# A change to a kernel

A Trainium2 kernel in raw Bass. Each change is traced through the code before it is run; then its result is given, and at the end why.

## The inputs

From the reference program:

~~~python
kernel_name = 'mk_seq_preln_d1_jaxref_r8_9956cf'
_drawn_inputs = setup_inputs
def setup_inputs(seed: int=0):
    np.random.seed(seed)
    _w = jnp.asarray
    def _L0_attn_setup():
        import jax, jax.numpy as jnp
        import numpy as np
        NUM_HEADS = 16
        EPS = 1e-06
        def _split_heads(t, h):
            b, s, d = t.shape
            return t.reshape(b, s, h, d // h).transpose(0, 2, 1, 3)
        key = jax.random.key(seed)
        ks = jax.random.split(key, 6)
        b, s, d = (4, 512, 128)
        scale = 1.0 / np.sqrt(d)
        return {'x': jax.random.normal(ks[0], (b, s, d), dtype=jnp.float32), 'wq': jax.random.normal(ks[1], (d, d), dtype=jnp.float32) * scale, 'wk': jax.random.normal(ks[2], (d, d), dtype=jnp.float32) * scale, 'wv': jax.random.normal(ks[3], (d, d), dtype=jnp.float32) * scale, 'wo': jax.random.normal(ks[4], (d, d), dtype=jnp.float32) * scale, 'bo': jnp.zeros((d,), dtype=jnp.float32)}
    _L0_attn_in = _L0_attn_setup()
    def _L0_ffn_setup():
        import jax, jax.numpy as jnp
        import numpy as np
        D_MODEL = 128
        N_EXPERTS = 16
        TOP_K = 2
        EXPERT_DIM = 128
        SHARED_DIM = 256
        B, T = (2, 128)
        key = jax.random.key(seed)
        ks = jax.random.split(key, 7)
        std = 0.02
        return {'x': jax.random.normal(ks[0], (B, T, D_MODEL), dtype=jnp.float32), 'router_w': jax.random.normal(ks[1], (N_EXPERTS, D_MODEL), dtype=jnp.float32) * std, 'gate_up_w': jax.random.normal(ks[2], (N_EXPERTS, D_MODEL, 2 * EXPERT_DIM), dtype=jnp.float32) * std, 'down_w': jax.random.normal(ks[3], (N_EXPERTS, EXPERT_DIM, D_MODEL), dtype=jnp.float32) * std, 'shared_gate_w': jax.random.normal(ks[4], (SHARED_DIM, D_MODEL), dtype=jnp.float32) * std, 'shared_up_w': jax.random.normal(ks[5], (SHARED_DIM, D_MODEL), dtype=jnp.float32) * std, 'shared_down_w': jax.random.normal(ks[6], (D_MODEL, SHARED_DIM), dtype=jnp.float32) * std}
    _L0_ffn_in = _L0_ffn_setup()
    _d = {'L0_attn_x': _L0_attn_in['x'], 'L0_attn_wq': _L0_attn_in['wq'], 'L0_attn_wk': _L0_attn_in['wk'], 'L0_attn_wv': _L0_attn_in['wv'], 'L0_attn_wo': _L0_attn_in['wo'], 'L0_attn_bo': _L0_attn_in['bo'], 'L0_ffn_router_w': _L0_ffn_in['router_w'], 'L0_ffn_gate_up_w': _L0_ffn_in['gate_up_w'], 'L0_ffn_down_w': _L0_ffn_in['down_w'], 'L0_ffn_shared_gate_w': _L0_ffn_in['shared_gate_w'], 'L0_ffn_shared_up_w': _L0_ffn_in['shared_up_w'], 'L0_ffn_shared_down_w': _L0_ffn_in['shared_down_w']}
    _x0 = _d['L0_attn_x']
    _d['L0_attn_x'] = jax.random.normal(jax.random.fold_in(jax.random.key(seed), 1), (16, 256, 128), dtype=_x0.dtype)
    del _x0
    return _d
def setup_inputs(seed=0):
    import zlib
    import numpy as np
    out = dict(_drawn_inputs(seed))
    spreads = {'L0_attn_bo': (0.0, 0.1)}
    factors = {'L0_attn_wq': 3.425,
     'L0_ffn_router_w': 8.0,
     'L0_ffn_gate_up_w': 8.0,
     'L0_ffn_down_w': 8.0,
     'L0_ffn_shared_gate_w': 6.899,
     'L0_ffn_shared_up_w': 6.837,
     'L0_ffn_shared_down_w': 6.81}
    for name, (base, spread) in spreads.items():
        noise = np.random.default_rng([zlib.crc32(name.encode()), seed]).standard_normal(out[name].shape)
        drawn = base * np.exp(spread * noise) if base else spread * noise
        out[name] = jnp.asarray(drawn.astype(out[name].dtype))
    for name, factor in factors.items():
        out[name] = (out[name] * factor).astype(out[name].dtype)
    return out
~~~

## The kernel

This version passes the check below. Parts that the changes do not touch are left out, as marked.

~~~python
import concourse.bass as bass
from concourse import mybir
from contextlib import ExitStack
P = 128
D = 128
HEADS = 16
HD = D // HEADS
BATCHES, SEQ = 16, 256
TOKENS = BATCHES * SEQ
EXPERTS, TOP_K = 16, 2
EXP_DIM = 128
SHARED = 256
LN_EPS, ATT_EPS = 1e-5, 1e-6
QUAD = 4
QTOK = QUAD * P
NQ = TOKENS // QTOK
SPQ = QTOK // SEQ
RK = D + HEADS
REGION = TOKENS + P
REGION_BLOCKS = REGION // P
ROW = D + 2
SKIP = 1 << 20
PAIRS = TOP_K * TOKENS
MAX_BLOCKS = PAIRS // P + EXPERTS - 1
BODY = 16
TURNS = -(-MAX_BLOCKS // BODY)
# ... lines 27 to 34 stand in the diff
C_BASE = C_IOTA + EXPERTS
C_SLOT = C_BASE + EXPERTS
C_CUM = C_SLOT + 1
C_ALL = C_CUM + 2 * EXPERTS
W_Q, W_KV, W_O, W_R = 0, D, 3 * D, 4 * D
W_ALL = 4 * D + EXPERTS
F_GU = 0
F_DN = EXPERTS * 2 * EXP_DIM
F_SG = F_DN + EXPERTS * D
F_SU = F_SG + SHARED
F_SD = F_SU + SHARED
F_ALL = F_SD + SHARED // P * D
def preln_block(nc, x, w_att, bo, w_ffn, consts, tokid, out):
    F32, BF16 = mybir.dt.float32, mybir.dt.bfloat16
    U32, I32 = mybir.dt.uint32, mybir.dt.int32
# ... lines 50 to 52 left out
    with ExitStack() as ctx:
        def sb(name, shape, dt=F32):
            return ctx.enter_context(nc.sbuf_tensor(name, shape, dt))
# ... lines 56 to 61 left out
        res_v = results.rearrange("(k q b p j) c -> k q p b (j c)", k=TOP_K, b=SPQ, p=P, j=2)
        X = sb("X", [P, NQ * QTOK])
        X1 = sb("X1", [P, NQ * QTOK])
        ZT = sb("ZT", [P, NQ * QTOK])
# ... lines 66 to 68 left out
        TOK = sb("TOK", [P, NQ * QUAD * TOP_K], U32)
# ... lines 70 to 76 left out
        a_stat = sb("a_stat", [P, QUAD, 6])
        a_mv = sb("a_mv", [P, QUAD, 2])
        a_rs = sb("a_rs", [P, 6, QUAD])
# ... lines 80 to 87 left out
        V = sb("V", [P, 2, QUAD, D + 4])
# ... lines 89 to 93 left out
        c_stat = sb("c_stat", [P, QUAD, 6])
        c_mv = sb("c_mv", [P, QUAD, 2])
        c_rs = sb("c_rs", [P, 6, QUAD])
        Z = sb("Z", [P, 2, QUAD, TOP_K, ROW])
        zT = sb("zT", [P, QTOK])
        top = sb("top", [P, QUAD, 8])
        top_i = sb("top_i", [P, QUAD, 8], U32)
        onehot = sb("onehot", [P, QUAD, TOP_K, EXPERTS])
# ... lines 102 to 105 left out
        slot_k = sb("slot_k", [P, QUAD, TOP_K, EXPERTS])
        ROWS = sb("ROWS", [P, 2, QUAD, TOP_K], U32)
        gate_e = sb("gate_e", [P, QUAD, TOP_K])
        gate_1 = sb("gate_1", [P, QUAD, TOP_K])
        pad = sb("pad", [P, ROW])
        pad_at = sb("pad_at", [1, EXPERTS], I32)
        nb_a = sb("nb_a", [EXPERTS, P], I32)
        nb_b = sb("nb_b", [EXPERTS, P], I32)
        nb = sb("nb", [EXPERTS, P])
        before = sb("before", [P, EXPERTS])
        before_nb = sb("before_nb", [P, EXPERTS])
        blk = sb("blk", [P, 8])
        table_f = sb("table_f", [P, 2])
        table_b = sb("table_b", [1, LEAD + P], I32)
        table_e = sb("table_e", [1, LEAD + P], I32)
        XS = sb("XS", [P, BODY, ROW])
        Y = sb("Y", [P, BODY, D])
        xT = sb("xT", [P, 2, P])
# ... lines 124 to 131 stand in the diff
        pQ = pb("pQ", [P, 512])
        pKVN = pb("pKVN", [P, QUAD, 256])
        pKV = pb("pKV", [P, 2, 256])
        pN = pb("pN", [P, QUAD, 256])
        pZ = pb("pZ", [P, 512])
        pO = pN[:, 0:2, :].rearrange("p a c -> p (a c)")
        pL = pZ[:, 0:QUAD * EXPERTS].rearrange("p (t e) -> p t e", e=EXPERTS)
        pR = pZ[:, 128:128 + QUAD * EXPERTS].rearrange("p (t e) -> p t e", e=EXPERTS)
        pX = pT[:, 0:P]
        pGU = [pQ, pZ]
        pHT = pKV[:, 0, 0:P]
        pY = pKVN[:, 0, 0:D]
        pSG = pKVN[:, 2:4, :].rearrange("p a c -> p (a c)")
        pSU = pN[:, 0:2, :].rearrange("p a c -> p (a c)")
        pSD = pN[:, 2, :]
        s_cn, s_wa, s_wf = sem("s_cn"), sem("s_wa"), sem("s_wf")
        waited = sem("waited")
        s_x = sem("s_x")
        s_ones, s_tri, s_bo, s_bo_all = sem("s_ones"), sem("s_tri"), sem("s_bo"), sem("s_bo_all")
        s_xb = sem("s_xb")
        a_stats, a_aggr, a_rstd, a_norm = sem("a_stats"), sem("a_aggr"), sem("a_rstd"), sem("a_norm")
        a_ln, a_y, a_n1, a_n2 = sem("a_ln"), sem("a_y"), sem("a_n1"), sem("a_n2")
        a_shift = sem("a_shift")
        c_ln, c_y, c_n1, c_n2 = sem("c_ln"), sem("c_y"), sem("c_n1"), sem("c_n2")
        a_T, a_xT, a_q, a_kv = sem("a_T"), sem("a_xT"), sem("a_q"), sem("a_kv")
        a_rk, a_ek, a_rq, a_eq, a_v = sem("a_rk"), sem("a_ek"), sem("a_rq"), sem("a_eq"), sem("a_v")
        a_kf, a_qf = sem("a_kf"), sem("a_qf")
        b_kv, b_mask1, b_mask, b_num = sem("b_kv"), sem("b_mask1"), sem("b_mask"), sem("b_num")
        b_den, b_rden, b_att = sem("b_den"), sem("b_rden"), sem("b_att")
        b_T, b_aT, b_wo = sem("b_T"), sem("b_aT"), sem("b_wo")
        c_x1, c_stats, c_aggr, c_rstd = sem("c_x1"), sem("c_stats"), sem("c_aggr"), sem("c_rstd")
        c_z, c_zdup, c_T, c_zT, c_zT2 = sem("c_z"), sem("c_zdup"), sem("c_T"), sem("c_zT"), sem("c_zT2")
        c_lg, c_top, c_idx = sem("c_lg"), sem("c_top"), sem("c_idx")
        c_oh, c_ch, c_rank, c_chq, c_cha = sem("c_oh"), sem("c_ch"), sem("c_rank"), sem("c_chq"), sem("c_cha")
        c_slot, c_slotk, c_rows = sem("c_slot"), sem("c_slotk"), sem("c_rows")
        c_ge, c_g1, c_pay = sem("c_ge"), sem("c_g1"), sem("c_pay")
# ... lines 168 to 175 left out
        h_gu, h_silu, h_h, h_d, h_add = sem("h_gu"), sem("h_silu"), sem("h_h"), sem("h_d"), sem("h_add")
        yl = [sem("yl0"), sem("yl1")]
        c_sum, c_out, s_out = sem("c_sum"), sem("c_out"), sem("s_out")
        def wait(eng, semaphore, count):
            if not isinstance(count, int) or count > 0:
                eng.wait_ge(semaphore, count)
        def quad(t, q):
            return t[:, bass.ds(q * QTOK, QTOK)]
        def steps(eng, step):
            for s in range(3):
                step(s, s % 2)
            with eng.Fori(0, 2) as it:
                for u in range(2):
                    step(it * 2 + (3 + u), (3 + u) % 2)
            for s in range(7, NQ + 2):
                step(s, s % 2)
        def wait_apart(eng, semaphore, count):
            eng.wait_ge(semaphore, count)
            eng.sem_inc(waited, 1)
        def has(s, lag):
            return not isinstance(s, int) or 0 <= s - lag < NQ
        def values(eng, row, start, count, most):
            return nc.values_load_multi_w_load_instructions(
                row[0:1, bass.ds(start, count)], engines=(eng.engine,), min_val=0, max_val=most,
                skip_runtime_bounds_check_because="the table is clamped where it is made")[1]
        def pads(eng, half):
            n = EXPERTS // 2
            for at in values(eng, pad_at, half * n, n, EXPERTS * REGION - P):
                eng.dma_start(routed[bass.ds(at, P), :], pad[:, :]).then_inc(t_pads, 16)
        block = ctx.enter_context(nc.Block())
        @block.sync
        def _(sp):
            sp.dma_start(quad(X, 0).rearrange("p (b f) -> p b f", b=SPQ), x_v[0]).then_inc(s_x, 16)
            sp.dma_start(bo_row[0:1, :], bo).then_inc(s_bo, 16)
            sp.wait_ge(s_x, 16)
            with sp.Fori(1, NQ) as q:
                sp.dma_start(quad(X, q).rearrange("p (b f) -> p b f", b=SPQ),
                             x_v[bass.ds(q, 1)].rearrange("o p b f -> (o p) b f")).then_inc(s_x, 16)
                wait_apart(sp, s_x, q * 16 + 16)
# ... lines 215 to 218 left out
            for s_ in scat:
                sp.wait_ge(s_, 16 * QUAD * TOP_K * NQ // 2)
            sp.wait_ge(t_table, 2)
            def load(it):
                at = values(sp, table_b, it * BODY + LEAD, BODY, EXPERTS * REGION_BLOCKS)
                for j in range(BODY):
                    wait(sp, ysc[j], it * 16)
                    sp.dma_start(XS[:, j, :], routed[bass.ds(at[j] * P, P), :]).then_inc(xs[j], 16)
            load(0)
            with sp.Fori(1, TURNS) as it:
                load(it)
            for s_ in ysc:
                sp.wait_ge(s_, 16 * TURNS)
            def load_y(q, par):
                for k in range(TOP_K):
                    sp.dma_start(YL[:, par, k, :].rearrange("p (b f) -> p b f", b=SPQ),
                                 res_v[k, bass.ds(q, 1)].rearrange("o p b f -> (o p) b f")
# ... lines 236 to 238 left out
            with sp.Fori(1, NQ // 2) as it:
                for par in range(2):
                    sp.wait_ge(c_sum, it * 2 + (par - 1))
                    load_y(it * 2 + par, par)
            sp.wait_ge(s_out, 16 * NQ)
        @block.gpsimd
        def _(pool):
            pool.wait_ge(s_bo_all, 2)
            bo_q = bo_all[:, :].unsqueeze(1).to_broadcast([P, QUAD, D])
            with pool.Fori(0, NQ) as q:
                pool.wait_ge(s_x, q * 16 + 16)
                nc.gpsimd.tensor_tensor(quad(X1, q).rearrange("p (t c) -> p t c", t=QUAD),
                                        quad(X, q).rearrange("p (t c) -> p t c", t=QUAD),
                                        bo_q, ALU.add).then_inc(s_xb, 1)
            def dispatch(q, par):
                pool.wait_ge(c_rows, q + 1)
                pool.wait_ge(c_pay, q + 1)
                wait_apart(pool, c_zdup, q + 1)
                for t in range(QUAD):
                    for k in range(TOP_K):
                        nc.gpsimd.indirect_dma_start(
                            routed, bass.IndirectOffsetOnAxis(ap=ROWS[:, par, t, k:k + 1], axis=0),
                            Z[:, par, t, k, :], None).then_inc(scat[par], 16)
            with pool.Fori(0, NQ // 2) as it:
                for par in range(2):
                    dispatch(it * 2 + par, par)
            with pool.Fori(0, TURNS) as it:
                for j in range(BODY):
                    wait_apart(pool, s_y, it * BODY + (j + 1))
                    nc.gpsimd.indirect_dma_start(
                        results, bass.IndirectOffsetOnAxis(ap=XS[:, j, D:D + 1].bitcast(U32), axis=0),
                        Y[:, j, :], None, bounds_check=PAIRS - 1, oob_is_err=False).then_inc(ysc[j], 16)
            with pool.Fori(0, NQ // 2) as it:
                for par in range(2):
                    pool.wait_ge(yl[par], it * 32 + 32)
                    nc.gpsimd.tensor_tensor(ysum[:, par, :], YL[:, par, 0, :], YL[:, par, 1, :],
                                            ALU.add).then_inc(c_sum, 1)
                    pool.wait_ge(c_out, it * 2 + (par + 1))
        @block.scalar
        def _(act):
            act.dma_start(CN[:, :], consts).then_inc(s_cn, 16)
            act.dma_start(WA[:, :], w_att).then_inc(s_wa, 16)
            act.dma_start(TOK[:, :], tokid).then_inc(s_cn, 16)
            act.dma_start(WF[:, :], w_ffn).then_inc(s_wf, 16)
            def rstd(mv, rs, aggr, ln, y, q):
                act.wait_ge(aggr, q + 1)
                nc.scalar.activation(rs[:, 0, :], mv[:, :, 1], ACT.Ln, bias=eps[:, 0:1]).then_inc(ln, 1)
                act.wait_ge(ln, q + 1)
                nc.scalar.activation(rs[:, 1, :], rs[:, 0, :], ACT.Exp, scale=-0.5).then_inc(y, 1)
            act.preload_act_table_set("natural_log_exp_and_others")
            rstd(a_mv, a_rs, a_aggr, a_ln, a_y, 0)
            def norm1(q, par):
                act.wait_ge(a_shift, q + 1)
                wait(act, a_T, q - 1)
                for t in range(QUAD):
                    i = nc.scalar.activation(XN[:, par, t, :], X[:, bass.ds(q * QTOK + t * D, D)], ACT.Identity,
                                             bias=a_rs[:, 5, t:t + 1], scale=a_rs[:, 4, t:t + 1])
# ... lines 296 to 346 stand in the diff
                wait(act, s_h, n - 1)
                nc.scalar.activation(sg[:, j % 2, :], pGU[j % 2][:, 0:EXP_DIM], ACT.Silu).then_inc(s_silu, 1)
# ... lines 349 to 370 stand in the diff
                        scaled(n - 3, (j - 3) % BODY)
            body(0, True)
            with act.Fori(1, TURNS) as it:
                body(it, False)
# ... lines 375 to 384 stand in the diff
            nc.vector.memset(ones[:, :], 1.0)
            nc.vector.memset(chosen_all[:, :], 0.0)
            nc.vector.memset(table_e[0:1, 0:LEAD], 0).then_inc(t_table, 1)
            nc.vector.memset(eps[:, :], LN_EPS)
            nc.vector.memset(pad[:, :], 0.0).then_inc(t_pad, 1)
            nc.vector.memset(V[:, :, :, D:D + 1], 1.0).then_inc(s_ones, 1)
            dve.wait_ge(t_pad, 1)
            nc.vector.memset(pad[:, D:D + 1].bitcast(U32), SKIP).then_inc(s_ones, 1)
            dve.wait_ge(s_cn, 32)
# ... lines 394 to 429 stand in the diff
                                                c_mv[:, t, 0:1], c_rs[:, 4, t:t + 1], ALU.subtract, ALU.mult)
                i.then_inc(c_z, 1)
            def mask(q):
                dve.wait_ge(b_kv, q + 1)
                wait(dve, b_num, q)
                nc.vector.tensor_tensor(
                    KV[:, :, 0:D], pKV[:, :, 0:D],
                    CN[:, C_MASK:C_MASK + D].unsqueeze(1).to_broadcast([P, SPQ, D]), ALU.mult).then_inc(b_mask1, 1)
                nc.vector.tensor_tensor(
                    KV[:, :, D:RK], pKV[:, :, D:D + 1].to_broadcast([P, SPQ, HEADS]),
                    CN[:, C_MASK + D:C_MASK + RK].unsqueeze(1).to_broadcast([P, SPQ, HEADS]),
                    ALU.mult).then_inc(b_mask, 1)
            def attend(q):
                dve.wait_ge(b_num, q + 1)
                nc.vector.tensor_scalar(den[:, :, :], pN[:, :, D:RK], ATT_EPS, None, ALU.add).then_inc(b_den, 1)
                dve.wait_ge(b_den, q + 1)
                nc.vector.reciprocal(rden[:, :, :], den[:, :, :]).then_inc(b_rden, 1)
                dve.wait_ge(b_rden, q + 1)
                wait(dve, b_T, q)
                nc.vector.tensor_tensor(
# ... lines 450 to 459 stand in the diff
                                               ALU.add, ALU.max).then_inc(a_kf, 1)
            def route(q, par):
                wait_apart(dve, c_lg, q + 1)
# ... lines 463 to 486 stand in the diff
                nc.vector.tensor_tensor(
                    slot[:, :, :], pR,
                    CN[:, C_BASE:C_BASE + EXPERTS].unsqueeze(1).to_broadcast([P, QUAD, EXPERTS]), ALU.add).then_inc(c_slot, 1)
                dve.wait_ge(c_chq, q + 1)
                nc.vector.tensor_tensor(chosen_all[:, :], chosen_all[:, :], chosen_q[:, :], ALU.add).then_inc(c_cha, 1)
                dve.wait_ge(c_slot, q + 1)
                nc.vector.tensor_tensor(slot_k[:, :, :, :], onehot[:, :, :, :],
                                        slot[:, :, :].unsqueeze(2).to_broadcast([P, QUAD, TOP_K, EXPERTS]),
                                        ALU.mult).then_inc(c_slotk, 1)
                dve.wait_ge(c_slotk, q + 1)
# ... lines 497 to 525 stand in the diff
                dve.wait_ge(s_Tx, n + 1)
                wait(dve, s_gu, n - 1)
                nc.vector.tensor_copy(xT[:, j % 2, :], pX).then_inc(s_xT, 1)
            def hidden(n, j):
                dve.wait_ge(s_silu, n + 1)
                wait(dve, s_Th, n - 1)
                nc.vector.tensor_tensor(h[:, j % 2, :], pGU[j % 2][:, EXP_DIM:2 * EXP_DIM], sg[:, j % 2, :],
                                        ALU.mult).then_inc(s_h, 1)
            def hidden_t(n, j):
# ... lines 535 to 544 stand in the diff
                nc.vector.tensor_tensor(x1, pSD, x1, ALU.add).then_inc(h_add, 1)
            dve.wait_ge(t_cnt, 1)
            cnt = pZ[0:EXPERTS, 0:P]
            nc.vector.tensor_scalar(nb_a[:, :], cnt, float(P - 1), None, ALU.add).then_inc(t_nba, 1)
            nc.vector.tensor_tensor(pad_at[0:1, :], pZ[0:1, 256:256 + EXPERTS], CN[0:1, C_BASE:C_BASE + EXPERTS],
                                    ALU.add).then_inc(t_pad, 1)
            dve.wait_ge(t_nba, 1)
# ... lines 552 to 558 stand in the diff
            slot_id = CN[:, C_SLOT:C_SLOT + 1]
            nc.vector.tensor_scalar(before[:, :], cum, slot_id, None, ALU.is_le).then_inc(t_v, 1)
            dve.wait_ge(t_v, 1)
            nc.vector.tensor_tensor(before_nb[:, :], before[:, :], nbs, ALU.mult).then_inc(t_v, 1)
            nc.vector.tensor_reduce(blk[:, 0:1], before[:, :], AX.X, ALU.add).then_inc(t_v, 1)
            dve.wait_ge(t_v, 3)
            nc.vector.tensor_reduce(blk[:, 1:2], before_nb[:, :], AX.X, ALU.add).then_inc(t_v, 1)
            nc.vector.tensor_scalar(blk[:, 2:3], blk[:, 0:1], float(REGION_BLOCKS), slot_id, ALU.mult, ALU.add).then_inc(t_v, 1)
            nc.vector.tensor_scalar(table_f[:, 1:2], blk[:, 0:1], float(EXPERTS - 1), None, ALU.min)
# ... lines 568 to 590 stand in the diff
                    if not (first and j < 2):
                        hidden_t(n - 2, (j - 2) % BODY)
            body(0, True)
            with dve.Fori(1, TURNS) as it:
                body(it, False)
# ... lines 596 to 607 stand in the diff
            pe.wait_ge(s_bo, 16)
            pe.wait_ge(s_cn, 32)
            pe.wait_ge(s_wa, 16)
            def step(s, par):
                par1 = 1 - par
                if has(s, 0):
                    pe.wait_ge(a_norm, s + 1)
                    wait(pe, b_aT, s - 1)
                    wait(pe, a_xT, s)
                    for t in range(QUAD):
                        i = nc.tensor.transpose(pT[:, t * P:(t + 1) * P], XN[:, par, t, :], ident)
                    i.then_inc(a_T, 1)
                if has(s, 1):
                    q = s - 1
                    pe.wait_ge(a_kf, q + 1)
                    pe.wait_ge(a_v, q + 1)
                    wait(pe, b_mask, q)
                    for b in range(SPQ):
                        for j in range(2):
                            i = nc.tensor.matmul(pKV[:, b, 0:D + 1], KF[:, par1, 2 * b + j, :],
                                                 V[:, par1, 2 * b + j, 0:D + 1], start=(j == 0), stop=(j == 1))
                    i.then_inc(b_kv, 1)
                if has(s, 0):
                    pe.wait_ge(a_xT, s + 1)
                    wait(pe, a_qf, s)
                    nc.tensor.matmul(pQ[:, :], WA[:, W_Q:W_Q + D], XNT[:, par, :], start=True, stop=True).then_inc(a_q, 1)
                if has(s, 1):
# ... lines 635 to 637 left out
                    wait(pe, b_att, q)
                    wait(pe, c_x1, q)
                    for t in range(QUAD):
                        i = nc.tensor.matmul(pN[:, t, 0:RK], QF[:, par1, t * P:(t + 1) * P], KV[:, t // 2, :],
                                             start=True, stop=True)
                    i.then_inc(b_num, 1)
                if has(s, 0):
                    wait(pe, a_kf, s)
                    wait(pe, a_v, s)
                    for t in range(QUAD):
                        i = nc.tensor.matmul(pKVN[:, t, :], XNT[:, par, t * P:(t + 1) * P], WA[:, W_KV:W_KV + 2 * D],
                                             start=True, stop=True)
                    i.then_inc(a_kv, 1)
                if has(s, 2):
                    q = s - 2
                    pe.wait_ge(c_z, q + 1)
                    wait(pe, c_slot, q)
                    for t in range(QUAD):
                        i = nc.tensor.transpose(pZ[:, t * P:(t + 1) * P], Z[:, par, t, 0, 0:D], ident)
                    i.then_inc(c_T, 1)
                if has(s, 1):
# ... lines 659 to 663 left out
                if has(s, 2):
                    q = s - 2
                    pe.wait_ge(c_zT, q + 1)
                    for t in range(QUAD):
                        i = nc.tensor.matmul(pL[:, t, :], zT[:, t * P:(t + 1) * P], WA[:, W_R:W_R + EXPERTS],
                                             start=True, stop=True)
                    i.then_inc(c_lg, 1)
                if has(s, 1):
# ... lines 672 to 677 left out
                if has(s, 2):
                    q = s - 2
                    pe.wait_ge(c_ch, q + 1)
                    wait(pe, c_cha, q)
# ... lines 682 to 692 left out
            def rows_t(n, it, j):
                pe.wait_ge(xs[j], it * 16 + 16)
                wait(pe, s_xT, n)
                nc.tensor.transpose(pX, XS[:, j, 0:D], ident).then_inc(s_Tx, 1)
            def gate_up(n, j, e):
                pe.wait_ge(s_xT, n + 1)
                wait(pe, s_h, n - 1)
                nc.tensor.matmul(pGU[j % 2][:, 0:2 * EXP_DIM], xT[:, j % 2, :],
                                 WF[:, bass.ds(e * (2 * EXP_DIM) + F_GU, 2 * EXP_DIM)], start=True, stop=True).then_inc(s_gu, 1)
            def hidden_t(n, j):
                pe.wait_ge(s_h, n + 1)
                wait(pe, s_hT, n)
                nc.tensor.transpose(pHT, h[:, j % 2, :], ident).then_inc(s_Th, 1)
            def down(n, j, e):
                pe.wait_ge(s_hT, n + 1)
                wait(pe, s_y, n)
                nc.tensor.matmul(pY, hT[:, j % 2, :], WF[:, bass.ds(e * D + F_DN, D)], start=True, stop=True).then_inc(s_D, 1)
            def shared_gu(i):
                wait(pe, h_h, i)
                zt = ZT[:, bass.ds(i * HALF, HALF)]
                for f in range(2):
# ... lines 714 to 736 stand in the diff
                    if not (first and j < 2):
                        hidden_t(n - 2, (j - 2) % BODY)
                    if not (first and j < 3):
                        down(n - 3, (j - 3) % BODY, e[j - 3 + LEAD])
            pe.wait_ge(c_cha, NQ)
            pe.wait_ge(c_slot, NQ)
            nc.tensor.matmul(pZ[0:EXPERTS, 0:P], chosen_all[:, :], ones[:, :], start=True, stop=True)
            nc.tensor.matmul(pZ[0:1, 256:256 + EXPERTS], ones[:, 0:1], chosen_all[:, :], start=True, stop=True).then_inc(t_cnt, 1)
            pe.wait_ge(s_wf, 16)
            pe.wait_ge(c_zT2, NQ)
            shared_gu(0)
            pe.wait_ge(t_nb, 1)
# ... lines 749 to 765 stand in the diff
                body(it, False)
            e = values(pe, table_e, BLOCKS, LEAD, EXPERTS - 1)
            gate_up(BLOCKS - 1, BODY - 1, e[LEAD - 1])
            hidden_t(BLOCKS - 2, BODY - 2)
            down(BLOCKS - 3, BODY - 3, e[LEAD - 3])
# ... lines 771 to 776 stand in the diff
    import concourse.bacc as bacc
    from concourse.bass_utils import run_bass_kernel_spmd
    f32 = np.float32
    t = lambda a: np.asarray(a).T
    w_att = np.ascontiguousarray(np.concatenate(
        [t(L0_attn_wq), t(L0_attn_wk), t(L0_attn_wv), t(L0_attn_wo), t(L0_ffn_router_w)], axis=1))
    gate_up = np.asarray(L0_ffn_gate_up_w).transpose(1, 0, 2).reshape(D, -1)
    down = np.asarray(L0_ffn_down_w).transpose(1, 0, 2).reshape(EXP_DIM, -1)
    s_down = t(L0_ffn_shared_down_w).reshape(SHARED // P, P, D).transpose(1, 0, 2).reshape(P, -1)
    w_ffn = np.ascontiguousarray(np.concatenate(
        [gate_up, down, t(L0_ffn_shared_gate_w), t(L0_ffn_shared_up_w), s_down], axis=1))
    i, c = np.arange(P)[:, None], np.arange(P)[None, :]
    e = np.arange(EXPERTS)[None, :]
    consts = np.zeros((P, C_ALL), f32)
# ... lines 791 to 799 left out
    q, b, j, k = np.meshgrid(np.arange(NQ), np.arange(SPQ), np.arange(2), np.arange(TOP_K), indexing="ij")
# ... lines 801 to 815 left out
~~~

## The check

Each version is built for the chip and then run in the instruction-level simulator with its race detector on. The run must end, and the outputs must be finite and agree with the reference within bounds. A version can fail by a data race, a semaphore race, a deadlock, NaN or inf, wrong values, a read of memory that it has not written, or a refusal by the build. The simulator fills memory that was never written with NaN and refuses most reads of bytes that still belong to an earlier tile. The race detector takes semaphore waits and drains, with what follows from them, as order. Queue order serves between TensorE's matmuls and transposes, except in the row-tile case below; on another engine it does not order a compute instruction's write after an earlier compute instruction's read, whatever the distance. It also counts as data races, when nothing orders them, two engines on one PSUM bank and 32-partition quadrant, reads included; two matmuls from different row tiles of one tiling mode into one bank and quadrant; and two Pool instructions in which different Q7 cores both read or both write the same 16 partitions, the cores being counted from each operand's start partition. A wait on an engine's compute instruction covers its earlier compute instructions. Most reads of SBUF or PSUM bytes last written under another tensor's name are refused, padding included.

## Change 1, to the kernel above

~~~diff
--- before.py
+++ after.py
@@ -27,8 +27,8 @@
 BLOCKS = TURNS * BODY
 HALF = 2 * P
 HALVES = TOKENS // HALF
-PER_TURN = 2
-AHEAD = HALVES - PER_TURN * TURNS
+AHEAD = 5
+AFTER = AHEAD + TURNS
 LEAD = 4
 C_IDENT, C_TRI, C_MASK = 0, P, 2 * P
 C_IOTA = C_MASK + RK
@@ -124,8 +124,8 @@
         sg = sb("sg", [P, 2, EXP_DIM])
         h = sb("h", [P, 2, EXP_DIM])
         hT = sb("hT", [P, 2, P])
-        sh_s = sb("sh_s", [P, 2, 2 * HALF])
-        sh_h = sb("sh_h", [P, 2, 2 * HALF])
+        sh_s = sb("sh_s", [P, 2 * HALF])
+        sh_h = sb("sh_h", [P, 2 * HALF])
         YL = sb("YL", [P, 2, TOP_K, QTOK])
         ysum = sb("ysum", [P, 2, QTOK])
         pT = pb("pT", [P, 512])
@@ -296,51 +296,53 @@
                 i.then_inc(a_norm, 1)
             norm1(0, 0)
             def step(s, par):
-                par1, par2 = 1 - par, par
-                if has(s, 0):
+                this, att_, last = has(s, 0), has(s, 1), has(s, 2)
+                coming = not isinstance(s, int) or s + 1 < NQ
+                if this:
                     act.wait_ge(a_T, s + 1)
                     wait(act, a_kv, s - 1)
                     nc.scalar.copy(XNT[:, par, :], pT[:, :]).then_inc(a_xT, 1)
-                if has(s, 2):
-                    q = s - 2
-                    rstd(c_mv, c_rs, c_aggr, c_ln, c_y, q)
-                if not isinstance(s, int) or s + 1 < NQ:
-                    rstd(a_mv, a_rs, a_aggr, a_ln, a_y, s + 1)
-                if has(s, 2):
-                    act.wait_ge(c_z, q + 1)
-                    nc.scalar.copy(Z[:, par2, :, 1, 0:D], Z[:, par2, :, 0, 0:D]).then_inc(c_zdup, 1)
-                if has(s, 0):
                     act.wait_ge(a_q, s + 1)
                     nc.scalar.activation(rq[:, :], pQ[:, :], ACT.Relu, scale=-1.0).then_inc(a_rq, 1)
                     act.wait_ge(a_rq, s + 1)
                     wait(act, a_qf, s)
                     nc.scalar.activation(eq[:, :], rq[:, :], ACT.Exp, scale=-1.0).then_inc(a_eq, 1)
+                if coming:
+                    rstd(a_mv, a_rs, a_aggr, a_ln, a_y, s + 1)
+                if last:
+                    rstd(c_mv, c_rs, c_aggr, c_ln, c_y, s - 2)
+                if this:
                     act.wait_ge(a_kv, s + 1)
                     nc.scalar.activation(rk[:, :, :], pKVN[:, :, 0:D], ACT.Relu, scale=-1.0).then_inc(a_rk, 1)
-                    wait(act, b_kv, s - 1)
-                    nc.scalar.copy(V[:, par, :, 0:D], pKVN[:, :, D:2 * D]).then_inc(a_v, 1)
                     act.wait_ge(a_rk, s + 1)
                     wait(act, a_kf, s)
                     nc.scalar.activation(ek[:, :, :], rk[:, :, :], ACT.Exp, scale=-1.0).then_inc(a_ek, 1)
-                if has(s, 2):
+                if last:
                     q = s - 2
                     act.wait_ge(c_T, q + 1)
                     wait(act, c_lg, q)
                     nc.scalar.copy(zT[:, :], pZ[:, :]).then_inc(c_zT, 1)
-                    act.wait_ge(c_zT, q + 1)
-                    nc.scalar.copy(quad(ZT, q), zT[:, :]).then_inc(c_zT2, 1)
-                if has(s, 1):
+                if this:
+                    wait(act, b_kv, s - 1)
+                    nc.scalar.copy(V[:, par, :, 0:D], pKVN[:, :, D:2 * D]).then_inc(a_v, 1)
+                if att_:
                     q = s - 1
                     act.wait_ge(b_T, q + 1)
                     wait(act, b_wo, q)
                     nc.scalar.copy(attT[:, :], pT[:, :]).then_inc(b_aT, 1)
-                if not isinstance(s, int) or s + 1 < NQ:
-                    norm1(s + 1, par1)
-                if has(s, 2):
+                if last:
                     q = s - 2
                     act.wait_ge(c_top, q + 1)
                     wait(act, c_g1, q)
                     nc.scalar.activation(gate_e[:, :, :], top[:, :, 0:TOP_K], ACT.Exp, scale=-1.0).then_inc(c_ge, 1)
+                if coming:
+                    norm1(s + 1, 1 - par)
+                if last:
+                    q = s - 2
+                    act.wait_ge(c_z, q + 1)
+                    nc.scalar.copy(Z[:, par, :, 1, 0:D], Z[:, par, :, 0, 0:D]).then_inc(c_zdup, 1)
+                    act.wait_ge(c_zT, q + 1)
+                    nc.scalar.copy(quad(ZT, q), zT[:, :]).then_inc(c_zT2, 1)
             steps(act, step)
             def silu(n, j):
                 act.wait_ge(s_gu, n + 1)
@@ -349,22 +351,20 @@
             def scaled(n, j):
                 act.wait_ge(s_D, n + 1)
                 nc.scalar.activation(Y[:, j, :], pY, ACT.Copy, scale=XS[:, j, D + 1:D + 2]).then_inc(s_y, 1)
-            def shared(i, par):
+            def shared(i):
                 act.wait_ge(h_gu, i + 1)
-                wait(act, h_h, i - 1)
-                nc.scalar.activation(sh_s[:, par, :], pSG, ACT.Silu).then_inc(h_silu, 1)
-            shared(0, 0)
+                wait(act, h_h, i)
+                nc.scalar.activation(sh_s[:, :], pSG, ACT.Silu).then_inc(h_silu, 1)
+            shared(0)
             act.wait_ge(t_pad, 2)
             pads(act, 1)
-            shared(1, 1)
-            with act.Fori(1, AHEAD // 2) as it:
-                for par in range(2):
-                    shared(it * 2 + par, par)
+            with act.Fori(1, AHEAD) as i:
+                shared(i)
             def body(it, first):
                 for j in range(BODY):
                     n = it * BODY + j
-                    if j % 8 == 2:
-                        shared(it * 2 + (AHEAD + j // 8), j // 8)
+                    if j == 2:
+                        shared(it + AHEAD)
                     if not (first and j < 1):
                         silu(n - 1, (j - 1) % BODY)
                     if not (first and j < 3):
@@ -375,10 +375,17 @@
             silu(BLOCKS - 1, BODY - 1)
             for k in range(3):
                 scaled(BLOCKS - 3 + k, BODY - 3 + k)
-            with act.Fori(0, NQ) as q:
+            def store(q):
                 act.wait_ge(c_out, q + 1)
                 act.dma_start(out_v[bass.ds(q, 1)].rearrange("o p b f -> (o p) b f"),
                               quad(X1, q).rearrange("p (b f) -> p b f", b=SPQ)).then_inc(s_out, 16)
+            shared(AFTER)
+            shared(AFTER + 1)
+            with act.Fori(0, HALVES - AFTER - 2) as q:
+                shared(q + (AFTER + 2))
+                store(q)
+            with act.Fori(HALVES - AFTER - 2, NQ) as q:
+                store(q)
         @block.vector
         def _(dve):
             nc.vector.memset(ones_row[:, :], 1.0)
@@ -394,36 +401,33 @@
             nc.vector.tensor_copy(tri[:, :], CN[:, C_TRI:C_TRI + P]).then_inc(s_tri, 1)
             dve.wait_ge(s_bo_all, 1)
             nc.vector.tensor_copy(bo_all[:, :], pQ[:, 0:D]).then_inc(s_bo_all, 1)
-            def norm_stats(src, stat, mv, stats, aggr, q):
+            def bn_stats(src, stat, stats, q):
                 for t in range(QUAD):
                     i = nc.vector.bn_stats(stat[:, t, :], src[:, bass.ds(q * QTOK + t * D, D)])
                 i.then_inc(stats, 1)
+            def bn_aggr(stat, mv, stats, aggr, q):
                 wait_apart(dve, stats, q + 1)
                 for t in range(QUAD):
                     i = nc.vector.bn_aggr(mv[:, t, :], stat[:, t, :])
                 i.then_inc(aggr, 1)
-            def newton(mv, rs, y, n1, n2, rstd, q):
+            def newton1(mv, rs, y, n1, q):
                 dve.wait_ge(y, q + 1)
                 nc.vector.scalar_tensor_tensor(rs[:, 2, :], mv[:, :, 1], LN_EPS, rs[:, 1, :], ALU.add, ALU.mult).then_inc(n1, 1)
+            def newton2(rs, n1, n2, q):
                 dve.wait_ge(n1, q + 1)
                 nc.vector.scalar_tensor_tensor(rs[:, 3, :], rs[:, 2, :], -0.5, rs[:, 1, :], ALU.mult, ALU.mult).then_inc(n2, 1)
+            def newton3(rs, n2, rstd, q):
                 dve.wait_ge(n2, q + 1)
                 nc.vector.scalar_tensor_tensor(rs[:, 4, :], rs[:, 3, :], 1.5, rs[:, 1, :], ALU.add, ALU.mult).then_inc(rstd, 1)
-                dve.wait_ge(rstd, q + 1)
-            def stats1(q):
-                wait_apart(dve, s_x, q * 16 + 16)
-                norm_stats(X, a_stat, a_mv, a_stats, a_aggr, q)
-            def scales1(q):
-                newton(a_mv, a_rs, a_y, a_n1, a_n2, a_rstd, q)
+            def shift1(q):
+                dve.wait_ge(a_rstd, q + 1)
                 nc.vector.scalar_tensor_tensor(a_rs[:, 5, :], a_mv[:, :, 0], -1.0, a_rs[:, 4, :], ALU.mult, ALU.mult).then_inc(a_shift, 1)
             def residual(q):
                 dve.wait_ge(b_wo, q + 1)
                 dve.wait_ge(s_xb, q + 1)
                 nc.vector.tensor_tensor(quad(X1, q), pO, quad(X1, q), ALU.add).then_inc(c_x1, 1)
-                wait_apart(dve, c_x1, q + 1)
-                norm_stats(X1, c_stat, c_mv, c_stats, c_aggr, q)
             def norm2(q, par, turn):
-                newton(c_mv, c_rs, c_y, c_n1, c_n2, c_rstd, q)
+                dve.wait_ge(c_rstd, q + 1)
                 wait(dve, scat[par], turn)
                 for t in range(QUAD):
                     i = nc.vector.tensor_scalar(Z[:, par, t, 0, 0:D], X1[:, bass.ds(q * QTOK + t * D, D)],
@@ -450,10 +454,11 @@
                     att[:, :, :].rearrange("p t (h d) -> p t h d", d=HD),
                     pN[:, :, 0:D].rearrange("p t (h d) -> p t h d", d=HD),
                     rden[:, :, :].unsqueeze(3).to_broadcast([P, QUAD, HEADS, HD]), ALU.mult).then_inc(b_att, 1)
-            def features(q, par):
+            def features_q(q, par):
                 dve.wait_ge(a_eq, q + 1)
                 wait(dve, b_num, q - 1)
                 nc.vector.scalar_tensor_tensor(QF[:, par, :], pQ[:, :], 1.0, eq[:, :], ALU.add, ALU.max).then_inc(a_qf, 1)
+            def features_k(q, par):
                 dve.wait_ge(a_ek, q + 1)
                 wait(dve, b_kv, q - 1)
                 nc.vector.scalar_tensor_tensor(KF[:, par, :, :], pKVN[:, :, 0:D], 1.0, ek[:, :, :],
@@ -463,24 +468,25 @@
                 for t in range(QUAD):
                     i = nc.vector.max(top[:, t, :], pL[:, t, :])
                 i.then_inc(c_top, 1)
+                nc.vector.tensor_copy(Z[:, par, :, :, D].bitcast(U32),
+                                      TOK[:, bass.ds(q * QUAD * TOP_K, QUAD * TOP_K)].rearrange("p (t k) -> p t k", k=TOP_K))
                 wait_apart(dve, c_top, q + 1)
                 for t in range(QUAD):
                     i = nc.vector.max_index(top_i[:, t, :], top[:, t, :], pL[:, t, :])
                 i.then_inc(c_idx, 1)
+                dve.wait_ge(c_ge, q + 1)
+                nc.vector.tensor_scalar(gate_1[:, :, :], gate_e[:, :, :], 1.0, None, ALU.add).then_inc(c_g1, 1)
                 dve.wait_ge(c_idx, q + 1)
                 nc.vector.tensor_tensor(
                     onehot[:, :, :, :],
                     CN[:, C_IOTA:C_IOTA + EXPERTS].unsqueeze(1).unsqueeze(1).to_broadcast([P, QUAD, TOP_K, EXPERTS]),
                     top_i[:, :, 0:TOP_K].unsqueeze(3).to_broadcast([P, QUAD, TOP_K, EXPERTS]),
                     ALU.is_equal).then_inc(c_oh, 1)
+                dve.wait_ge(c_g1, q + 1)
+                nc.vector.reciprocal(Z[:, par, :, :, D + 1], gate_1[:, :, :]).then_inc(c_pay, 1)
                 dve.wait_ge(c_oh, q + 1)
                 nc.vector.tensor_tensor(chosen[:, :, :], onehot[:, :, 0, :], onehot[:, :, 1, :], ALU.add).then_inc(c_ch, 1)
-                dve.wait_ge(c_ge, q + 1)
-                nc.vector.tensor_scalar(gate_1[:, :, :], gate_e[:, :, :], 1.0, None, ALU.add).then_inc(c_g1, 1)
-                nc.vector.tensor_copy(Z[:, par, :, :, D].bitcast(U32),
-                                      TOK[:, bass.ds(q * QUAD * TOP_K, QUAD * TOP_K)].rearrange("p (t k) -> p t k", k=TOP_K))
-                dve.wait_ge(c_g1, q + 1)
-                nc.vector.reciprocal(Z[:, par, :, :, D + 1], gate_1[:, :, :]).then_inc(c_pay, 1)
+                dve.wait_ge(c_ch, q + 1)
                 with nc.allow_low_precision("counts up to 32 are exact in bfloat16"):
                     nc.vector.tensor_reduce(chosen_q[:, :], chosen[:, :, :].rearrange("p t e -> p e t"), AX.X, ALU.add).then_inc(c_chq, 1)
                 dve.wait_ge(c_rank, q + 1)
@@ -497,29 +503,58 @@
                 with nc.allow_low_precision("row numbers are whole and below 2 ** 24"):
                     nc.vector.tensor_reduce(ROWS[:, par, :, :], slot_k[:, :, :, :], AX.X, ALU.add).then_inc(c_rows, 1)
             def step(s, par):
-                if has(s, 2):
+                this, att_, last = has(s, 0), has(s, 1), has(s, 2)
+                coming = not isinstance(s, int) or s + 1 < NQ
+                if last:
                     residual(s - 2)
-                if has(s, 1):
+                if att_:
                     mask(s - 1)
-                if not isinstance(s, int) or s + 1 < NQ:
-                    stats1(s + 1)
-                if has(s, 2):
+                if coming:
+                    wait_apart(dve, s_x, (s + 1) * 16 + 16)
+                    bn_stats(X, a_stat, a_stats, s + 1)
+                if last:
+                    wait_apart(dve, c_x1, s - 1)
+                    bn_stats(X1, c_stat, c_stats, s - 2)
+                if coming:
+                    bn_aggr(a_stat, a_mv, a_stats, a_aggr, s + 1)
+                if last:
+                    bn_aggr(c_stat, c_mv, c_stats, c_aggr, s - 2)
+                if this:
+                    features_q(s, par)
+                if coming:
+                    newton1(a_mv, a_rs, a_y, a_n1, s + 1)
+                if last:
+                    newton1(c_mv, c_rs, c_y, c_n1, s - 2)
+                if coming:
+                    newton2(a_rs, a_n1, a_n2, s + 1)
+                if last:
+                    newton2(c_rs, c_n1, c_n2, s - 2)
+                if coming:
+                    newton3(a_rs, a_n2, a_rstd, s + 1)
+                if last:
+                    newton3(c_rs, c_n2, c_rstd, s - 2)
+                if coming:
+                    shift1(s + 1)
+                if last:
                     q = s - 2
                     turn = (q // 2) * 128 if isinstance(q, int) else dve_turn(s, par)
                     norm2(q, par, turn)
-                if has(s, 1):
+                if att_:
                     attend(s - 1)
-                if has(s, 0):
-                    features(s, par)
-                if not isinstance(s, int) or s + 1 < NQ:
-                    scales1(s + 1)
-                if has(s, 2):
+                if this:
+                    features_k(s, par)
+                if last:
                     route(s - 2, par)
             def dve_turn(s, par):
                 q = s - 2
                 return (q - 1) * 64 if par == 1 else q * 64
-            stats1(0)
-            scales1(0)
+            wait_apart(dve, s_x, 16)
+            bn_stats(X, a_stat, a_stats, 0)
+            bn_aggr(a_stat, a_mv, a_stats, a_aggr, 0)
+            newton1(a_mv, a_rs, a_y, a_n1, 0)
+            newton2(a_rs, a_n1, a_n2, 0)
+            newton3(a_rs, a_n2, a_rstd, 0)
+            shift1(0)
             dve.wait_ge(s_tri, 1)
             steps(dve, step)
             def rows(n, j):
@@ -535,10 +570,10 @@
                 dve.wait_ge(s_Th, n + 1)
                 wait(dve, s_D, n - 1)
                 nc.vector.tensor_copy(hT[:, j % 2, :], pHT).then_inc(s_hT, 1)
-            def shared_h(i, par):
+            def shared_h(i):
                 dve.wait_ge(h_silu, i + 1)
-                wait(dve, h_d, i - 1)
-                nc.vector.tensor_tensor(sh_h[:, par, :], pSU, sh_s[:, par, :], ALU.mult).then_inc(h_h, 1)
+                wait(dve, h_d, i)
+                nc.vector.tensor_tensor(sh_h[:, :], pSU, sh_s[:, :], ALU.mult).then_inc(h_h, 1)
             def shared_add(i):
                 dve.wait_ge(h_d, i + 1)
                 x1 = X1[:, bass.ds(i * HALF, HALF)]
@@ -552,7 +587,7 @@
             nc.vector.tensor_single_scalar(nb_b[:, :], nb_a[:, :], 7, ALU.arith_shift_right).then_inc(t_nbb, 1)
             dve.wait_ge(t_nbb, 1)
             nc.vector.tensor_copy(nb[:, :], nb_b[:, :]).then_inc(t_nb, 1)
-            shared_h(0, 0)
+            shared_h(0)
             dve.wait_ge(t_cum, 1)
             cum = pZ[:, 0:EXPERTS]
             nbs = pZ[:, EXPERTS:2 * EXPERTS]
@@ -568,23 +603,22 @@
             dve.wait_ge(t_v, 5)
             nc.vector.tensor_scalar(table_f[:, 0:1], blk[:, 2:3], blk[:, 1:2], float(EXPERTS * REGION_BLOCKS),
                                     ALU.subtract, ALU.min).then_inc(t_tab, 1)
+            shared_h(1)
             dve.wait_ge(t_row, 1)
             nc.vector.tensor_copy(table_b[0:1, LEAD:], pZ[0:1, P:2 * P])
             nc.vector.tensor_copy(table_e[0:1, LEAD:], pZ[0:1, 2 * P:3 * P]).then_inc(t_table, 1)
             shared_add(0)
-            shared_h(1, 1)
-            shared_add(1)
-            with dve.Fori(1, AHEAD // 2) as it:
-                for par in range(2):
-                    shared_h(it * 2 + par, par)
-                    shared_add(it * 2 + par)
+            with dve.Fori(1, AHEAD - 1) as i:
+                shared_h(i + 1)
+                shared_add(i)
+            shared_add(AHEAD - 1)
             def body(it, first):
                 for j in range(BODY):
                     n = it * BODY + j
-                    if j % 8 == 2:
-                        shared_h(it * 2 + (AHEAD + j // 8), j // 8)
-                    if j % 8 == 5:
-                        shared_add(it * 2 + (AHEAD + j // 8))
+                    if j == 2:
+                        shared_h(it + AHEAD)
+                    if j == 5:
+                        shared_add(it + AHEAD)
                     rows(n, j)
                     if not (first and j < 1):
                         hidden(n - 1, (j - 1) % BODY)
@@ -596,12 +630,24 @@
             hidden(BLOCKS - 1, BODY - 1)
             hidden_t(BLOCKS - 2, BODY - 2)
             hidden_t(BLOCKS - 1, BODY - 1)
-            dve.wait_ge(h_add, HALVES)
-            with dve.Fori(0, NQ // 2) as it:
+            def total(q, par):
+                dve.wait_ge(c_sum, q + 1)
+                nc.vector.tensor_tensor(quad(X1, q), quad(X1, q), ysum[:, par, :], ALU.add).then_inc(c_out, 1)
+            dve.wait_ge(h_add, AFTER)
+            shared_h(AFTER)
+            with dve.Fori(0, 2) as it:
                 for par in range(2):
-                    q = it * 2 + par
-                    dve.wait_ge(c_sum, q + 1)
-                    nc.vector.tensor_tensor(quad(X1, q), quad(X1, q), ysum[:, par, :], ALU.add).then_inc(c_out, 1)
+                    shared_h(it * 2 + (par + AFTER + 1))
+                    shared_add(it * 2 + (par + AFTER))
+                    total(it * 2 + par, par)
+            for q in range(4, NQ):
+                i = AFTER + q
+                if i + 1 < HALVES:
+                    shared_h(i + 1)
+                if i < HALVES:
+                    shared_add(i)
+                dve.wait_ge(h_add, min(2 * q + 2, i + 1))
+                total(q, q % 2)
         @block.tensor
         def _(pe):
             pe.wait_ge(s_ones, 2)
@@ -714,23 +760,23 @@
                     nc.tensor.matmul(pSG[:, f * HALF:(f + 1) * HALF], WF[:, F_SG + f * P:F_SG + (f + 1) * P], zt, start=True, stop=True)
                     l = nc.tensor.matmul(pSU[:, f * HALF:(f + 1) * HALF], WF[:, F_SU + f * P:F_SU + (f + 1) * P], zt, start=True, stop=True)
                 l.then_inc(h_gu, 1)
-            def shared_d(i, par):
+            def shared_d(i):
                 pe.wait_ge(h_h, i + 1)
                 wait(pe, h_add, i)
                 for t in range(2):
                     for f in range(2):
                         l = nc.tensor.matmul(pSD[:, t * D:(t + 1) * D],
-                                             sh_h[:, par, f * HALF + t * P:f * HALF + (t + 1) * P],
+                                             sh_h[:, f * HALF + t * P:f * HALF + (t + 1) * P],
                                              WF[:, F_SD + f * D:F_SD + (f + 1) * D], start=(f == 0), stop=(f == 1))
                 l.then_inc(h_d, 1)
             def body(it, first):
                 e = values(pe, table_e, it * BODY, BODY + LEAD, EXPERTS - 1)
                 for j in range(BODY):
                     n = it * BODY + j
-                    if j % 8 == 1:
-                        shared_gu(it * 2 + (AHEAD + j // 8))
-                    if j % 8 == 4:
-                        shared_d(it * 2 + (AHEAD + j // 8), j // 8)
+                    if j == 1:
+                        shared_gu(it + AHEAD)
+                    if j == 4:
+                        shared_d(it + AHEAD)
                     rows_t(n, it, j)
                     if not (first and j < 1):
                         gate_up(n - 1, (j - 1) % BODY, e[j - 1 + LEAD])
@@ -749,17 +795,16 @@
             pe.wait_ge(t_pad, 2)
             nc.tensor.matmul(pZ[:, 0:2 * EXPERTS], nb[:, :], CN[0:EXPERTS, C_CUM:C_CUM + 2 * EXPERTS],
                              start=True, stop=True).then_inc(t_cum, 1)
-            shared_d(0, 0)
+            shared_gu(1)
             pe.wait_ge(t_tab, 1)
             for a in range(2):
                 i = nc.tensor.matmul(pZ[0:1, 128 + a * P:128 + (a + 1) * P], table_f[:, a:a + 1], ident, start=True, stop=True)
             i.then_inc(t_row, 1)
-            shared_gu(1)
-            shared_d(1, 1)
-            with pe.Fori(1, AHEAD // 2) as it:
-                for par in range(2):
-                    shared_gu(it * 2 + par)
-                    shared_d(it * 2 + par, par)
+            shared_d(0)
+            with pe.Fori(1, AHEAD - 1) as i:
+                shared_gu(i + 1)
+                shared_d(i)
+            shared_d(AHEAD - 1)
             pe.wait_ge(t_table, 2)
             body(0, True)
             with pe.Fori(1, TURNS) as it:
@@ -771,6 +816,11 @@
             hidden_t(BLOCKS - 1, BODY - 1)
             down(BLOCKS - 2, BODY - 2, e[LEAD - 2])
             down(BLOCKS - 1, BODY - 1, e[LEAD - 1])
+            shared_gu(AFTER)
+            with pe.Fori(AFTER, HALVES - 1) as i:
+                shared_gu(i + 1)
+                shared_d(i)
+            shared_d(HALVES - 1)
 def kernel(L0_attn_x, L0_attn_wq, L0_attn_wk, L0_attn_wv, L0_attn_wo, L0_attn_bo, L0_ffn_router_w,
            L0_ffn_gate_up_w, L0_ffn_down_w, L0_ffn_shared_gate_w, L0_ffn_shared_up_w, L0_ffn_shared_down_w):
     import numpy as np
~~~

### Trace

1. The hunks in order.
   - Constants: `AHEAD = 5`, `AFTER = AHEAD + TURNS`. With TURNS = 5, HALVES = 16 and NQ = 8, AFTER is 10.
   - `sh_s` and `sh_h` lose their parity slot (single buffers).
   - ACT `step`: reordered. The pQ work comes first, then `rstd` a and c, `rk`, `ek`, `zT`, the `V` copy, `attT`, `gate_e`, `norm1`, the `Z` duplicate and the `ZT` copy.
   - ACT `shared`: waits `h_h >= i`. One half per turn, then halves 10..15 mixed with stores.
   - DVE `norm_stats`/`newton`/`features`: split and interleaved in `step`.
   - DVE `route`: TOK copy, gate and `chosen_q` moved.
   - DVE shared part: one half per turn; tail with `total`.
   - PE: same shape for `shared_gu`/`shared_d`, tail `Fori(AFTER, HALVES - 1)`.

2. Single buffers `sh_s` and `sh_h`. ACT writes `sh_s` for half i after `wait(act, h_h, i)`, so `shared_h(i-1)` has read it. DVE writes `sh_h` after `wait(dve, h_d, i)`, so `shared_d(i-1)` has read it. `shared_gu(i)` waits `h_h >= i`, which covers the reads of pSU and, through `h_silu`, of pSG. `shared_d(i)` waits `h_add >= i` for pSD. The buffers are safe.

3. Does the prologue deadlock? PE runs gu(0), cum, gu(1), the row matmuls after `t_tab`, d(0), then gu(2) d(1), gu(3) d(2), gu(4) d(3), d(4). DVE runs h(0), the table up to `t_tab`, h(1), which needs `h_d >= 1`, then the `t_row` copies and add(0). d(0) needs `h_h >= 1` and comes after `t_tab`, which precedes h(1) on DVE. The loop: h(2) needs d(1), which needs `h_add >= 1`, given by add(0). The last: add(4) needs d(4), which needs `h_h >= 5` and `h_add >= 4`, both issued before. No cycle.

4. The body. Turns 0..4 handle halves 5..9. gu stands at PE j = 1, silu at ACT j = 2, h at DVE j = 2, d at PE j = 4, add at DVE j = 5. h(5) needs `h_d >= 5`, from d(4) in the prologue; h(9) needs d(8) from turn 3. It closes.

5. The tail. PE: gu(10), then gu(11) d(10) up to gu(15) d(14), d(15). ACT: shared 10, 11, then shared(12) store(0) up to shared(15) store(3), stores 4..7. DVE: h(10); q = 0: h(11), add(10), total(0); q = 3: h(14), add(13), total(3); q = 4: h(15), add(14), total(4); q = 5: add(15). ACT's store(0) waits `c_out >= 1`, and of the shared silus total(0) needs none after silu 11, already issued. h(12) needs shared(12), issued before store(0). For values, total(4) needs halves 8 and 9 and waits `h_add >= 10`; total(5) waits min(12, 16) = 12; total(7) waits min(16, 18) = 16. All halves are summed before the store.

6. The normalisation split. `bn_aggr(a, s+1)` overwrites `a_mv`, which `shift1(s)` reads on the same engine. It waits `a_stats >= s+2`, an increment of a later DVE instruction than `shift1(s)`, so the read is covered. `newton3(s+1)` overwrites `a_rs[:, 4]`, read by ACT's `norm1(s)`. `newton1(s+1)` has waited `a_y >= s+2`, an ACT instruction after `norm1(s)`. The c chain has the same form through `c_stats` and `c_y`. It holds.

7. Deadlock within the attention step, taken at a middle s. ACT's pQ work needs PE's pQ matmul, which needs `a_qf >= s` from the previous step. DVE `features_q(s)` follows it. `rstd` a and c need the aggregates issued before. `norm2` gives `c_z`, PE gives `c_T`, ACT gives `c_zT`. PE then transposes att after `b_att`, ACT gives `b_aT`, PE gives `c_lg`, DVE gives `c_top`, ACT gives `c_ge`. Each arrow points forward in every queue on the printed lines. No cycle appears.

8. PSUM banks after the ACT reorder. pKVN is `[P, QUAD, 256]` fp32, 4 KiB per partition, two banks. Each holds two t rows, K in columns 0..127 and V in 128..255. So any pass over all t touches both banks, whether it reads K or V. The three readers in the attention step are:
   - ACT `rk`: `pKVN[:, :, 0:D]`
   - ACT `V` copy: `nc.scalar.copy(V[:, par, :, 0:D], pKVN[:, :, D:2 * D]).then_inc(a_v, 1)`
   - DVE `features_k`: reads `pKVN[:, :, 0:D]`

   Does something separate the DVE read from the ACT `V` copy? Before the change the ACT order was `rk`, `V`, `ek`. DVE's `dve.wait_ge(a_ek, q + 1)` therefore covered the `V` copy as an earlier ACT instruction. Now the order is `rk`, `ek`, `zT`, `V`, so `a_ek` no longer covers it.

9. Other possible orders between those two, at s = 0. ACT: `ek` increments `a_ek` to 1, `last` is false, `wait(act, b_kv, -1)` emits nothing, then the `V` copy starts. DVE: `features_k(0)` waits `a_ek >= 1`, and `wait(dve, b_kv, -1)` emits nothing. Its earlier waits are on `s_x`, `a_stats`, `a_eq`, `a_y` and the newton semaphores; the ACT ones precede `rk`. No wait on `a_v` stands on DVE before it, and none on `a_kf` stands on ACT between `ek` and the `V` copy (ACT's `wait(act, a_kf, s)` is for the previous quad). Both are released by the same `a_ek`. Nothing orders them in either direction.

10. A middle trip, s = 4. ACT also passes `c_T >= 3` before `V`, which comes from `norm2(2)` through PE, ahead of `attend(3)` and `features_k(4)` on DVE. That orders `V` after `norm2`, not against `features_k(4)`. `b_kv >= 3` is older still. The pair is unordered in every step 0..7.

11. The Trainium skill's PSUM page says two different engines among TensorE, ScalarE and VectorE on one bank and quadrant collide, ScalarE reads with VectorE reads included, even at disjoint columns. Disjoint K and V columns therefore do not save it, and the check counts reads.

12. The remaining moves. `zT` is rewritten after `c_T`, which depends through `c_z` and `newton1` on an ACT `Exp` later than the previous `ZT` copy. The TOK copy into `Z[..., D]` follows `norm2`'s `scat` wait and is covered by `c_pay` for the scatter. `chosen_q` now waits `c_ch`. pQ stays separated, since `features_q` waits `a_eq`, after `rq`. These hold.

13. Weighing. The shared pipeline and the tail end correctly with right counts. The fault met first, from step 0 and with no order on any schedule, is ACT's `V` copy against DVE's `features_k` on both pKVN banks. The forecast is a data race by PSUM bank conflict.

Verdict before the run: it fails with a data race (chance of passing: 4 in 100).

### Result

The version failed with a data race.

~~~text
PsumBankConflict: PSUM bank conflict (core 0): DVE READ(pKVN) and the earlier Activation READ(pKVN) both use PSUM bank 2, partitions 0-31, and nothing orders them: the earlier instruction is Activation instruction #18 and engine DVE is only synchronized with Activation instructions through #17.
Prior Instruction I-786 : ACT TensorCopy out=[dt.float32@V_set:[[1056, 128], [132, 4], [1, 128]]] in=[dt.float32@pKVN_set+128:[[1024, 128], [256, 4], [1, 128]]]  update:S[a_v]++1
Current Instruction I-1482 : DVE TensorScalarPtr wait:S[a_ek]>=1 out=[dt.float32@KF_set:[[1024, 128], [1, 512]]] in=[dt.float32@pKVN_set:[[1024, 128], [256, 4], [1, 128]], 1, dt.float32@ek_set:[[512, 128], [1, 512]]] op0=AluOpType.add reverse0=False op1=AluOpType.max reverse1=False apply_transpose=False is_tensor_scalar_addr=False is_scalar_tensor_tensor=True is_tensor_tensor_scan=False negate_second_output=False  update:S[a_kf]++1
~~~

## Trying a fix

Steps 8 and 9 found this. Activation #18 is the `V` copy, updating `a_v`; DVE's read of `pKVN` into `KF` waits `a_ek>=1`, which covers Activation only through #17. Bank 2 is shared, unordered. DVE needs a wait on `a_v`, which leaves the new ACT order standing.

~~~diff
--- before.py
+++ after.py
@@ -461,4 +461,5 @@
             def features_k(q, par):
                 dve.wait_ge(a_ek, q + 1)
+                dve.wait_ge(a_v, q + 1)
                 wait(dve, b_kv, q - 1)
                 nc.vector.scalar_tensor_tensor(KF[:, par, :, :], pKVN[:, :, 0:D], 1.0, ek[:, :, :],
~~~

The added wait puts every `features_k(q)` after `V` copy q, on both `pKVN` banks. The risk is a cycle: the `V` copy stands behind `zT`, which needs `c_T`, but that comes from `norm2`, ahead of `features_k` on DVE; its `b_kv` count is from an earlier step, and `attT` comes after it. Later `a_v` increments follow the counted ones on ACT. A second fault in the moved route or shared tail remains possible, but none shows in the printed lines. Chance of passing: 87 in 100.

The patched version passed the check.

The run confirms that the unordered pair was the fault and that the added wait closes it without a deadlock in the simulator; the patched version was not run on a chip. It cures the fault and keeps the new ACT order. It gives up the overlap of `features_k` with the `V` copy and, from step 2, with `zT`. The older `a_ek` wait is now implied by `a_v`. No other printed place shows the same slip.

## Why change 1 failed

The deciding rule is in the check and in the Trainium skill's PSUM page: two engines on one bank and quadrant conflict, reads included. Before the change these lines were protected only by position: the `V` copy stood before `ek`, so a wait on `ek` covered it.

A chip would be exposed too: the PSUM page measured ScalarE-read against VectorE-read raising `PSUM_COLLISION`, mostly with wrong data.

The trace in hindsight. The forecast was right. Step 8 decided it, seeing that "`a_ek` no longer covers it"; steps 10 and 11 closed the middle trips and the disjoint-column doubt.

Step 9 is right that the pair is unordered, but false in "Both are released by the same `a_ek`": of the two, only DVE's `features_k` waits on `a_ek`; at s = 0 the `V` copy emits no semaphore wait and simply follows `ek` in ACT's queue. The finding does not depend on it. Step 1 is loose in "The pQ work comes first": ACT's copy of `pT` into `XNT` still stands ahead of it. Nothing later rests on that either.

Step 7 rests partly on left-out PE lines for the att transpose and the output matmul. The patched version's pass supports its no-cycle finding, and the findings of steps 2 to 6 and 12.

To carry over. When an instruction that reads or writes a PSUM bank is moved later on its engine's queue, check every other engine's wait that used to cover it through a later increment, and compare by bank and quadrant rather than by columns.
